# Embedding-phase software pipeline deepened by one step on the Vector and GpSimd queues, and Tensor engine warm-up matmuls reworked and extended to the kernel start

A Trainium2 kernel in raw Bass, reviewed for correctness before it was run.

## The reference

~~~python
import numpy as np
import jax
import jax.numpy as jnp
def _softmax(x, axis=-1):
    return jax.nn.softmax(x, axis=axis)
def _gelu(x):
    return jax.nn.gelu(x, approximate=True)
def _silu(x):
    return jax.nn.silu(x)
def _sigmoid(x):
    return jax.nn.sigmoid(x)
def _layernorm(x, axis=-1, eps=1e-05):
    m = jnp.mean(x, axis=axis, keepdims=True)
    v = jnp.var(x, axis=axis, keepdims=True)
    return (x - m) / jnp.sqrt(v + eps)
def _scatter_add(tgt, idx, src, axis=0):
    return tgt.at[idx].add(src)
def _segment_sum(src, seg, n):
    return jax.ops.segment_sum(src, seg, n)
kernel_name = 'mk_vit_tower_d1_tok_img1024_r4_dc3cf2'
def setup_inputs(seed: int=0):
    np.random.seed(seed)
    _w = jnp.asarray
    def _rec_inputs():
        import jax
        import jax.numpy as jnp
        _rk = jax.random.key(seed)
        x = -0.00016672 + 0.999947 * jax.random.normal(jax.random.fold_in(_rk, 1), (16, 3, 96, 96), jnp.float32)
        return x
    x = _rec_inputs()
    def _L0_tok_setup():
        import jax, jax.numpy as jnp
        import numpy as np
        EPS = 1e-05
        PH = PW = 16
        def _layernorm(x, g, b):
            mu = jnp.mean(x, axis=-1, keepdims=True)
            var = jnp.mean(jnp.square(x - mu), axis=-1, keepdims=True)
            return (x - mu) * jax.lax.rsqrt(var + EPS) * g + b
        key = jax.random.key(seed)
        k1, k2 = jax.random.split(key)
        B, C, H, W_ = (64, 3, 96, 96)
        patch_dim, input_dim = (C * PH * PW, 256)
        img = jax.random.normal(k1, (B, C, H, W_), dtype=jnp.float32)
        W = jax.random.normal(k2, (patch_dim, input_dim), dtype=jnp.float32) * patch_dim ** (-0.5)
        return {'img': img, 'ln1_g': jnp.ones((patch_dim,), jnp.float32), 'ln1_b': jnp.zeros((patch_dim,), jnp.float32), 'W': W, 'b': jnp.zeros((input_dim,), jnp.float32), 'ln2_g': jnp.ones((input_dim,), jnp.float32), 'ln2_b': jnp.zeros((input_dim,), jnp.float32)}
    _L0_tok_all = _L0_tok_setup()
    _L0_tok_in = {k: v for k, v in _L0_tok_all.items() if k in ('ln1_g', 'ln1_b', 'W', 'b', 'ln2_g', 'ln2_b')}
    del _L0_tok_all
    def _L0_attn_setup():
        import jax, jax.numpy as jnp
        import numpy as np
        EMBED_DIM = 256
        NUM_HEADS = 16
        HEAD_DIM = EMBED_DIM // NUM_HEADS
        ALPHA = 1.0
        def _power_law_mask(seq_len, dtype):
            pos = jnp.arange(seq_len)
            delta = pos[None, :] - pos[:, None]
            log_d = jnp.log(jnp.maximum(delta, 0).astype(jnp.float32) + 1.0)
            mask = jnp.where(delta > 0, (-ALPHA * log_d).astype(dtype), jnp.zeros((), dtype))
            mask = jnp.where(delta < 0, jnp.asarray(-jnp.inf, dtype), mask)
            return mask
        key = jax.random.key(seed)
        k1, k2, k3 = jax.random.split(key, 3)
        B, S, D = (2, 512, EMBED_DIM)
        hidden_states = jax.random.normal(k1, (B, S, D), dtype=jnp.float32)
        w_attn = jax.random.normal(k2, (D, 3 * D), dtype=jnp.float32) * D ** (-0.5)
        b_attn = jnp.zeros((3 * D,), dtype=jnp.float32)
        w_proj = jax.random.normal(k3, (D, D), dtype=jnp.float32) * D ** (-0.5)
        b_proj = jnp.zeros((D,), dtype=jnp.float32)
        return {'hidden_states': hidden_states, 'w_attn': w_attn, 'b_attn': b_attn, 'w_proj': w_proj, 'b_proj': b_proj}
    _L0_attn_all = _L0_attn_setup()
    _L0_attn_in = {k: v for k, v in _L0_attn_all.items() if k in ('w_attn', 'b_attn', 'w_proj', 'b_proj')}
    del _L0_attn_all
    def _L0_ffn_setup():
        import jax, jax.numpy as jnp
        import numpy as np
        B, L, D = (4, 128, 256)
        E, TOP_K = (16, 4)
        F = 4 * D
        key = jax.random.key(seed)
        ks = jax.random.split(key, 6)
        scale = 0.02
        return {'x': jax.random.normal(ks[0], (B, L, D), jnp.float32), 'keys': jax.random.normal(ks[1], (E, D), jnp.float32), 'w1': jax.random.normal(ks[2], (E, F, D), jnp.float32) * scale, 'b1': jnp.zeros((E, F), jnp.float32), 'w2': jax.random.normal(ks[3], (E, D, F), jnp.float32) * scale, 'b2': jnp.zeros((E, D), jnp.float32), 'rw': jax.random.normal(ks[4], (E, D), jnp.float32) * scale, 'rb': jnp.zeros((E,), jnp.float32)}
    _L0_ffn_all = _L0_ffn_setup()
    _L0_ffn_in = {k: v for k, v in _L0_ffn_all.items() if k in ('keys', 'w1', 'b1', 'w2', 'b2', 'rw', 'rb')}
    del _L0_ffn_all
    return {'x': x, 'L0_tok_ln1_g': _L0_tok_in['ln1_g'], 'L0_tok_ln1_b': _L0_tok_in['ln1_b'], 'L0_tok_W': _L0_tok_in['W'], 'L0_tok_b': _L0_tok_in['b'], 'L0_tok_ln2_g': _L0_tok_in['ln2_g'], 'L0_tok_ln2_b': _L0_tok_in['ln2_b'], 'L0_attn_w_attn': _L0_attn_in['w_attn'], 'L0_attn_b_attn': _L0_attn_in['b_attn'], 'L0_attn_w_proj': _L0_attn_in['w_proj'], 'L0_attn_b_proj': _L0_attn_in['b_proj'], 'L0_ffn_keys': _L0_ffn_in['keys'], 'L0_ffn_w1': _L0_ffn_in['w1'], 'L0_ffn_b1': _L0_ffn_in['b1'], 'L0_ffn_w2': _L0_ffn_in['w2'], 'L0_ffn_b2': _L0_ffn_in['b2'], 'L0_ffn_rw': _L0_ffn_in['rw'], 'L0_ffn_rb': _L0_ffn_in['rb']}
def reference(x, L0_tok_ln1_g, L0_tok_ln1_b, L0_tok_W, L0_tok_b, L0_tok_ln2_g, L0_tok_ln2_b, L0_attn_w_attn, L0_attn_b_attn, L0_attn_w_proj, L0_attn_b_proj, L0_ffn_keys, L0_ffn_w1, L0_ffn_b1, L0_ffn_w2, L0_ffn_b2, L0_ffn_rw, L0_ffn_rb):
    import jax
    import jax.numpy as jnp
    def _L0_tok_ref(img, ln1_g, ln1_b, W, b, ln2_g, ln2_b):
        import jax, jax.numpy as jnp
        import numpy as np
        EPS = 1e-05
        PH = PW = 16
        def _layernorm(x, g, b):
            mu = jnp.mean(x, axis=-1, keepdims=True)
            var = jnp.mean(jnp.square(x - mu), axis=-1, keepdims=True)
            return (x - mu) * jax.lax.rsqrt(var + EPS) * g + b
        B, C, H, Wd = img.shape
        x = img.reshape(B, C, H // PH, PH, Wd // PW, PW)
        x = jnp.transpose(x, (0, 2, 4, 3, 5, 1))
        x = x.reshape(B, -1, PH * PW * C)
        x = _layernorm(x, ln1_g, ln1_b)
        x = jnp.einsum('bnd,de->bne', x, W) + b
        x = _layernorm(x, ln2_g, ln2_b)
        return x
    def _L0_attn_ref(hidden_states, w_attn, b_attn, w_proj, b_proj):
        import jax, jax.numpy as jnp
        import numpy as np
        EMBED_DIM = 256
        NUM_HEADS = 16
        HEAD_DIM = EMBED_DIM // NUM_HEADS
        ALPHA = 1.0
        def _power_law_mask(seq_len, dtype):
            pos = jnp.arange(seq_len)
            delta = pos[None, :] - pos[:, None]
            log_d = jnp.log(jnp.maximum(delta, 0).astype(jnp.float32) + 1.0)
            mask = jnp.where(delta > 0, (-ALPHA * log_d).astype(dtype), jnp.zeros((), dtype))
            mask = jnp.where(delta < 0, jnp.asarray(-jnp.inf, dtype), mask)
            return mask
        B, S, D = hidden_states.shape
        H, hd = (NUM_HEADS, HEAD_DIM)
        scaling = hd ** (-0.5)
        qkv = hidden_states @ w_attn + b_attn
        q, k, v = jnp.split(qkv, 3, axis=-1)
        q = q.reshape(B, S, H, hd).transpose(0, 2, 1, 3)
        k = k.reshape(B, S, H, hd).transpose(0, 2, 1, 3)
        v = v.reshape(B, S, H, hd).transpose(0, 2, 1, 3)
        scores = jnp.einsum('bhqd,bhkd->bhqk', q, k) * scaling
        scores = scores + _power_law_mask(S, scores.dtype)[None, None]
        attn = jax.nn.softmax(scores, axis=-1)
        out = jnp.einsum('bhqk,bhkd->bhqd', attn, v)
        out = out.transpose(0, 2, 1, 3).reshape(B, S, D)
        out = out @ w_proj + b_proj
        return out
    def _L0_ffn_ref(x, keys, w1, b1, w2, b2, rw, rb):
        import jax, jax.numpy as jnp
        import numpy as np
        B, L, D = (4, 128, 256)
        E, TOP_K = (16, 4)
        F = 4 * D
        diff = x[:, :, None, :] - keys
        dist2 = jnp.sum(diff * diff, axis=-1)
        logits = -dist2 + jnp.einsum('bld,ed->ble', x, rw) + rb
        topv, topi = jax.lax.top_k(logits, TOP_K)
        w = jax.nn.softmax(topv, axis=-1)
        hidden = jax.nn.gelu(jnp.einsum('bld,efd->blef', x, w1) + b1, approximate=False)
        exp_out = jnp.einsum('blef,edf->bled', hidden, w2) + b2
        sel = jnp.take_along_axis(exp_out, topi[..., None], axis=2)
        fused = jnp.sum(w[..., None] * sel, axis=2)
        return fused
    h = _L0_tok_ref(x, L0_tok_ln1_g, L0_tok_ln1_b, L0_tok_W, L0_tok_b, L0_tok_ln2_g, L0_tok_ln2_b)
    h = h + _L0_attn_ref(_layernorm(h, axis=-1), L0_attn_w_attn, L0_attn_b_attn, L0_attn_w_proj, L0_attn_b_proj)
    h = h + _L0_ffn_ref(_layernorm(h, axis=-1), L0_ffn_keys, L0_ffn_w1, L0_ffn_b1, L0_ffn_w2, L0_ffn_b2, L0_ffn_rw, L0_ffn_rb)
    return h
_drawn_inputs = setup_inputs
def setup_inputs(seed=0):
    import zlib
    import numpy as np
    out = dict(_drawn_inputs(seed))
    spreads = {'L0_tok_ln1_g': (1.0, 0.2),
     'L0_tok_ln1_b': (0.0, 0.1),
     'L0_tok_b': (0.0, 0.1),
     'L0_tok_ln2_g': (1.0, 0.2),
     'L0_tok_ln2_b': (0.0, 0.1),
     'L0_attn_b_attn': (0.0, 0.1),
     'L0_attn_b_proj': (0.0, 0.1),
     'L0_ffn_b1': (0.0, 0.277),
     'L0_ffn_b2': (0.0, 0.1),
     'L0_ffn_rb': (0.0, 0.8)}
    factors = {'L0_ffn_rw': 8.0}
    for name, (base, spread) in spreads.items():
        noise = np.random.default_rng([zlib.crc32(name.encode()), seed]).standard_normal(out[name].shape)
        drawn = base * np.exp(spread * noise) if base else spread * noise
        out[name] = jnp.asarray(drawn.astype(out[name].dtype))
    for name, factor in factors.items():
        out[name] = (out[name] * factor).astype(out[name].dtype)
    return out
~~~

## The kernel before

This version passed the check below.

Parts that the change does not touch are left out, as marked.

~~~python
import concourse.bass as bass
from concourse import mybir
from contextlib import ExitStack
import numpy as np
B, C, IMG, PATCH = 16, 3, 96, 16
SIDE = IMG // PATCH
SEQ = SIDE * SIDE
TOK = B * SEQ
P = 128
ROW_TILES = -(-TOK // P)
PAD_TOK = ROW_TILES * P
LAST_ROWS = TOK - (ROW_TILES - 1) * P
PATCH_DIM = C * PATCH * PATCH
PCH = PATCH_DIM // P
D = 256
DCH = D // P
HEADS, HD = 16, 16
HPC = P // HD
SLOT = 64
PAIRS = HEADS // 2
VW = 2 * HD + 2
HALF = TOK // 2
E, TOP_K, F = 16, 4, 1024
FCH = F // P
COPIES = TOK * TOP_K
E_TILES = ROW_TILES
OVERFLOW_TILES = (COPIES - E) // P
TILES = E + OVERFLOW_TILES
SURE_TILES = COPIES // P
RING = 6
SLACK = -TILES % RING
MAX_OVER = E_TILES - 1
WARM_UPS = 5
EPS = 1e-5
W1_COLS = DCH * F + FCH
W_COLS = W1_COLS + FCH * D
AT_W, AT_SLOT, AT_TOK, ROW_W = D, D + TOP_K, D + 2 * TOP_K, D + 2 * TOP_K + 1
AT_LG = PAIRS * VW
AT_POS = AT_LG + 2 * E
GROUPS = [(0, 2), (2, 3), (3, 5)]
CONSTS = {}
_at = 0
for _name, _n in (("ident", P), ("mask", SEQ), ("before", P), ("headmask", HPC), ("iota_e", E), ("base", E),
                  ("over_at", MAX_OVER), ("tri", E * E), ("iota_o", OVERFLOW_TILES), ("pad_tok", 1),
                  ("tok", ROW_TILES), ("row", 1), ("prim_e", E), ("prim_t", E)):
    CONSTS[_name] = (_at, _n)
    _at += _n
CONST_COLS = _at
ROWS = {}
_at = 0
for _name, _n in (("tok_b", D), ("g2", D), ("b2", D), ("proj_b", D), ("rb", E)):
    ROWS[_name] = (_at, _n)
    _at += _n
ROW_COLS = _at
COLS = {}
_at = 0
for _name, _n in (("g1", PCH), ("b1", PCH), ("bqkv", 6)):
    COLS[_name] = (_at, _n)
    _at += _n
COL_COLS = _at
def const_table():
    t = np.zeros((P, CONST_COLS), np.float32)
    def put(name, value):
        at, n = CONSTS[name]
        t[:, at:at + n] = np.asarray(value, np.float32).reshape(-1, n)
    q = np.arange(P)[:, None] % SLOT
    k = np.arange(SEQ)[None, :]
    m = np.where(k > q, -np.log(np.maximum(k - q, 0) + 1.0), 0.0)
    m = np.where(k < q, -1e30, m)
    m[q[:, 0] >= SEQ] = 0.0
    rows = np.arange(P)[:, None]
    put("mask", m)
    put("ident", np.eye(P))
    put("before", rows < rows.T)
    put("headmask", rows // HD == np.arange(HPC)[None, :])
    put("iota_e", np.arange(E))
    put("base", np.arange(E) * E_TILES * P)
# ... lines 78 to 86 left out
def build(nc, x_tok, consts, rows, cols, W, wattn, wproj, keysT, rwT, b2, wexp, out):
# ... lines 88 to 90 left out
    ALU = mybir.AluOpType
    ACT = mybir.ActivationFunctionType
    X = mybir.AxisListType.X
    ctx = ExitStack()
    with ctx:
        def sb(name, shape, dt=fp32):
            return ctx.enter_context(nc.sbuf_tensor(name, shape, dt))
        def sem(name):
            return ctx.enter_context(nc.semaphore(name))
        x_sorted = nc.dram_tensor("x_sorted", (E * E_TILES * P, ROW_W), fp32, kind="Internal").ap()
# ... lines 101 to 114 left out
        wattn_sb = sb("wattn_sb", [P, DCH, 3 * D])
        wproj_sb = sb("wproj_sb", [P, DCH, D])
        keys_sb = sb("keys_sb", [P, DCH, E])
        rw_sb = sb("rw_sb", [P, DCH, E])
# ... lines 119 to 121 left out
        b2_sb = sb("b2_sb", [E, D])
        ones = sb("ones", [P, P])
        half_neg = sb("half_neg", [P, ROW_TILES])
        blank = sb("blank", [P, ROW_W])
# ... lines 126 to 130 left out
        PT = space[:, 0:PAIRS * P].rearrange("p (a n) -> p a n", n=P)
        OT = space[:, 1024:1024 + DCH * PAD_TOK].rearrange("p (c n) -> p c n", c=DCH)
        xaT = space[:, 2304:2304 + DCH * PAD_TOK].rearrange("p (c n) -> p c n", c=DCH)
        QT = xs[:, 0:DCH * PAD_TOK].rearrange("p (c n) -> p c n", c=DCH)
        KT = xs[:, 1280:1280 + DCH * TOK].rearrange("p (c n) -> p c n", c=DCH)
        S = xs[:, 2432:2432 + 2 * HEADS * SEQ].rearrange("p (u a s) -> p u a s", u=2, s=SEQ)
# ... lines 137 to 150 left out
        O = sb("O", [P, HEADS, HD])
        sq = sb("sq", [P, D])
        x2n = sb("x2n", [P, ROW_TILES])
        L = sb("L", [P, ROW_TILES, E])
# ... lines 155 to 160 left out
        M = sb("M", [P, ROW_TILES, E])
# ... lines 162 to 165 left out
        WT = sb("WT", [E, PAD_TOK])
# ... lines 167 to 192 left out
        ps = ctx.enter_context(nc.psum_tensor("ps", [P, 8, 512], fp32))
        x_in = [sem(f"x_in{t}") for t in range(ROW_TILES)]
        const_in, row_in, col_in, W_in, wattn_in, wproj_in, small_in = (
            sem(n) for n in ("const_in", "row_in", "col_in", "W_in", "wattn_in", "wproj_in", "small_in"))
        pad_zero, half_set, warm_set, ones_set, Vz, Pz, OTz, blank_set = (
            sem(n) for n in ("pad_zero", "half_set", "warm_set", "ones_set", "Vz", "Pz", "OTz", "blank_set"))
        dve_step, act_step, pool_step = sem("dve_step"), sem("act_step"), sem("pool_step")
        var_ready = [sem(f"var_ready{i}") for i in range(4)]
# ... lines 201 to 229 left out
        STEPS = B // 2 + 4
# ... lines 231 to 253 left out
        def _(sp):
# ... lines 255 to 263 left out
            sp.dma_start(b2_sb[:, :], b2).then_inc(small_in, 16)
            sp.dma_start(wproj_sb[:, :, :], wproj.rearrange("(c p) n -> p c n", p=P)).then_inc(wproj_in, 16)
            sp.wait_ge(blank_set, 2)
            sp.dma_start(x_sorted.rearrange("(t p) n -> p t n", p=P),
# ... lines 268 to 273 left out
                sp.dma_start(wslot(i)[:, W1_COLS:], wexp[i, :, W1_COLS:]).then_inc(w2_in[i], 16)
            sp.wait_ge(scattered, 16 * ROW_TILES * TOP_K)
            for i in range(RING):
                sp.dma_start(xg[:, i, 0:ROW_W], x_sorted[i * E_TILES * P:(i * E_TILES + 1) * P, :]).then_inc(xg_in[i], 16)
            for t in range(ROW_TILES):
                sp.wait_ge(b2_out, t + 1)
                sp.dma_start(out[t * P:t * P + rows_of(t), :], h[0:rows_of(t), t, :]).then_inc(out_set, 16)
            sp.wait_ge(tables_ready, 1)
            used = sp.value_load(used_i[0:1, 0:1], min_val=SURE_TILES, max_val=TILES)
            def tiles_from(r, k):
                i = r * RING + k
                with sp.If(i < used):
                    e = sp.value_load(tile_ei[0:1, bass.ds(i, 1)], min_val=0, max_val=E - 1)
                    at = sp.value_load(tile_ti[0:1, bass.ds(i, 1)], min_val=0, max_val=E * E_TILES - 1)
                    sp.wait_ge(act_ready, 2 * (i - (RING - 1)))
                    sp.dma_start(wslot(k)[:, 0:W1_COLS], wexp[bass.ds(e, 1), :, 0:W1_COLS].rearrange("o p n -> (o p) n")
                                 ).then_inc(w1_in[k], 16)
                    sp.wait_ge(y_ps, i - (RING - 1))
                    sp.dma_start(wslot(k)[:, W1_COLS:], wexp[bass.ds(e, 1), :, W1_COLS:].rearrange("o p n -> (o p) n")
                                 ).then_inc(w2_in[k], 16)
                    sp.wait_ge(added, 16 * (i - (RING - 1)))
                    sp.dma_start(xg[:, k, 0:ROW_W], x_sorted[bass.ds(at * P, P), :]).then_inc(xg_in[k], 16)
                    if k + 1 < RING:
                        tiles_from(r, k + 1)
            with sp.Fori(1, (TILES + SLACK) // RING) as r:
                tiles_from(r, 0)
        @block.gpsimd
        def _(pool):
            G = nc.gpsimd
            steps = [0]
            def link(ins):
                steps[0] += 1
                ins.then_inc(pool_step, 1)
                pool.wait_ge(pool_step, steps[0])
            G.memset(x[LAST_ROWS:P, ROW_TILES - 1, :], 0.0).then_inc(pad_zero, 1)
            pool.wait_ge(pad_zero, 1)
            G.memset(half_neg[:, :], -0.5).then_inc(half_set, 1)
            G.memset(blank[:, 0:AT_TOK], 0.0).then_inc(blank_set, 1)
            G.memset(Vblk[:, B // 2:, :, :], 0.0).then_inc(Vz, 1)
            def inverse_std(i, t0, t1):
                pool.wait_ge(var_ready[i], t1)
                link(G.tensor_scalar(rstd[i][:, t0:t1], mv[i][:, t0:t1, 1], EPS, None, ALU.add))
                G.tensor_tensor(rstd[i][:, t0:t1], rstd[i][:, t0:t1], half_neg[:, 0:t1 - t0], ALU.pow).then_inc(rstd_ready[i], t1 - t0)
            pool.wait_ge(half_set, 1)
            for s in range(ROW_TILES + 4):
                if s < ROW_TILES:
                    inverse_std(0, s, s + 1)
                if s == 0:
                    pool.wait_ge(const_in, 16)
                    G.tensor_copy(blank[:, AT_TOK:ROW_W].bitcast(u32), K("pad_tok")).then_inc(blank_set, 1)
                if 0 <= s - 3 < ROW_TILES:
                    inverse_std(1, s - 3, s - 2)
                if 0 <= s - 4 < ROW_TILES:
                    inverse_std(2, s - 4, s - 3)
                t = s - 3
                if 0 <= t < ROW_TILES:
                    if t == 0:
                        pool.wait_ge(row_in, 16)
                    pool.wait_ge(h0_ready, t + 1)
                    link(G.tensor_tensor(h[:, t, :], h[:, t, :], R("g2"), ALU.mult))
                    G.tensor_tensor(h[:, t, :], h[:, t, :], R("b2"), ALU.add).then_inc(h_ready, 1)
            pool.wait_ge(xT_ps, ROW_TILES)
            G.memset(OT[:, :, TOK:PAD_TOK], 0.0).then_inc(OTz, 1)
            G.memset(Pr[:, :, :, :], 0.0).then_inc(Pz, 1)
            pool.wait_ge(xa_ready, ROW_TILES)
            G.tensor_tensor(h[:, :, :], h[:, :, :],
                            R("proj_b")[:, None, :].broadcast_to([P, ROW_TILES, D]), ALU.add).then_inc(hb_ready, 1)
            def subtract_max(t):
                pool.wait_ge(mx_ready, t + 1)
                u = t % 2
                G.tensor_tensor(S[:, u, :, :], S[:, u, :, :],
                                mx[:, u, :, None].broadcast_to([P, HEADS, SEQ]), ALU.subtract).then_inc(s_sub, 1)
            def mask_heads(hh):
                return G.tensor_scalar(Kblk[:, 1, B // 2:, hh, :], KT[:, 1, HALF:].rearrange("p (b s) -> p b s", s=SEQ),
                                       K("headmask")[:, hh:hh + 1], None, ALU.mult)
            def inverse_stds(t):
                for t0, t1 in GROUPS:
                    if t == last_attn(t1) + 2:
                        inverse_std(3, t0, t1)
            pool.wait_ge(kt_ready, 4)
            for hh in range(HPC // 2, HPC):
                o = mask_heads(hh)
            o.then_inc(kblk1p, 1)
            for t in range(B // 2):
                subtract_max(t)
                inverse_stds(t)
            pool.wait_ge(blank_out, 16)
            scatter(pool, 0)
            inverse_std(3, *GROUPS[2])
            for t in range(1, ROW_TILES):
                scatter(pool, t)
            pool.wait_ge(out_set, 16 * ROW_TILES)
            pool.wait_ge(out_blank, 16)
            pool.wait_ge(tables_ready, 1)
            used = pool.value_load(used_i[0:1, 0:1], min_val=SURE_TILES, max_val=TILES)
            def add_rows(i, k):
                pool.indirect_dma_start(
                    out=out[:, :], out_offset=bass.IndirectOffsetOnAxis(ap=xg[:, k, AT_TOK:ROW_W].bitcast(u32), axis=0),
                    in_=ysb[:, k % 2, :], in_offset=None, compute_op=ALU.add).then_inc(added, 16)
# ... lines 373 to 385 left out
        def _(act):
            A = nc.scalar
# ... lines 388 to 490 left out
            act.wait_ge(wt_ps, 1)
            A.copy(WT[:, 0:4 * P], ps[0:E, 4, :])
            A.copy(WT[:, 4 * P:PAD_TOK], ps[0:E, 5, 0:P]).then_inc(wt_ready, 1)
            act.wait_ge(tables_ready, 1)
            used = act.value_load(used_i[0:1, 0:1], min_val=SURE_TILES, max_val=TILES)
            def gelu_tile(i, k):
                for half in range(2):
                    act.wait_ge(up_ps, 2 * i + half + 1)
                    for f in range(FCH // 2):
                        fc = half * FCH // 2 + f
                        o = A.activation(hid[:, k % 2, fc, :], ps[:, 2 * (k % 2) + half, f * P:(f + 1) * P], ACT.Gelu,
                                         bias=wslot(k)[:, DCH * F + fc:DCH * F + fc + 1])
                    o.then_inc(act_ready, 1)
            for i in range(RING):
                gelu_tile(i, i)
            def tiles_from(r, k):
                with act.If(r * RING + k < used):
                    gelu_tile(r * RING + k, k)
                    if k + 1 < RING:
                        tiles_from(r, k + 1)
            with act.Fori(1, (TILES + SLACK) // RING) as r:
                tiles_from(r, 0)
        @block.vector
        def _(dve):
            steps = [0]
            def link(ins):
                steps[0] += 1
                ins.then_inc(dve_step, 1)
                dve.wait_ge(dve_step, steps[0])
            V = nc.vector
            V.memset(warm[:, :], 0.0).then_inc(warm_set, 1)
            V.memset(ones[:, :], 1.0).then_inc(ones_set, 1)
            V.memset(Vblk[:, 0:B // 2, :, :], 0.0).then_inc(Vz, 1)
            def rows_stats(i, t0, t1, src, width):
                parts = -(-width // 512)
                n = width // parts
                for t in range(t0, t1):
                    for j in range(parts):
                        o = V.bn_stats(stats[i][:, t, j, :], src(t)[:, j * n:(j + 1) * n])
                link(o)
                for t in range(t0, t1):
                    V.bn_aggr(mv[i][:, t, :], stats[i][:, t, 0:parts, :].rearrange("p a b -> p (a b)")).then_inc(var_ready[i], 1)
            def norm(i, dst, src, t):
                return V.tensor_scalar(dst, src, mv[i][:, t, 0:1], rstd[i][:, t:t + 1], ALU.subtract, ALU.mult)
            for s in range(ROW_TILES + 5):
                if s < ROW_TILES:
                    dve.wait_ge(x_in[s], 16)
                    if s == ROW_TILES - 1:
                        dve.wait_ge(pad_zero, 1)
                    rows_stats(0, s, s + 1, lambda t: x[:, t, :], PATCH_DIM)
                t = s - 1
                if 0 <= t < ROW_TILES:
                    dve.wait_ge(rstd_ready[0], t + 1)
                    dve.wait_ge(var_ready[0], t + 1)
                    norm(0, x[:, t, :], x[:, t, :], t).then_inc(xn_ready, 1)
                if s == 2:
                    dve.wait_ge(col_in, 16)
                    dve.wait_ge(W_in, 16)
                    o = V.tensor_scalar(shiftW[:, :], W_sb[:, 0, :], CL("b1")[:, 0:1], None, ALU.mult)
                    for c in range(1, PCH):
                        link(o)
                        o = V.scalar_tensor_tensor(out=shiftW[:, :], in0=W_sb[:, c, :], scalar=CL("b1")[:, c:c + 1],
                                                   in1=shiftW[:, :], op0=ALU.mult, op1=ALU.add)
                    o.then_inc(shift_ready, 1)
                if s == 3:
                    dve.wait_ge(row_in, 16)
                    dve.wait_ge(brow_ps, 1)
                    V.tensor_tensor(bias_row[:, :], ps[:, 7, 0:D], R("tok_b"), ALU.add).then_inc(brow_ready, 1)
                    dve.wait_ge(brow_ready, 1)
                t = s - 3
                if 0 <= t < ROW_TILES:
                    dve.wait_ge(emb_ps, t + 1)
                    V.tensor_tensor(h[:, t, :], ps[:, emb_bank(t), 0:D], bias_row[:, :], ALU.add).then_inc(emb_out, 1)
                    dve.wait_ge(emb_out, t + 1)
                    rows_stats(1, t, t + 1, lambda t: h[:, t, :], D)
                t = s - 5
                if 0 <= t < ROW_TILES:
                    dve.wait_ge(rstd_ready[2], t + 1)
                    dve.wait_ge(var_ready[2], t + 1)
                    norm(2, xa[:, t, 0:D], h[:, t, :], t).then_inc(xa_ready, 1)
                t = s - 4
                if 0 <= t < ROW_TILES:
                    dve.wait_ge(h_ready, t + 1)
                    rows_stats(2, t, t + 1, lambda t: h[:, t, :], D)
                t = s - 3
                if 0 <= t < ROW_TILES:
                    dve.wait_ge(rstd_ready[1], t + 1)
                    dve.wait_ge(var_ready[1], t + 1)
                    norm(1, h[:, t, :], h[:, t, :], t).then_inc(h0_ready, 1)
            dve.wait_ge(Vz, 2)
            for j in range(2):
                V.memset(Vblk[j * SLOT:(j + 1) * SLOT, :, :, 2 * HD + j], 1.0).then_inc(Vz, 1)
            def mask_heads(c, half, heads=range(HPC)):
                for hh in heads:
                    o = V.tensor_scalar(Kblk[:, c, half * B // 2:(half + 1) * B // 2, hh, :],
                                        KT[:, c, half * HALF:(half + 1) * HALF].rearrange("p (b s) -> p b s", s=SEQ),
                                        K("headmask")[:, hh:hh + 1], None, ALU.mult)
                return o
            def take_v(g):
                dve.wait_ge(v_ps, g + 1)
                V.tensor_copy(Vblk[SLOT:P, 4 * g:4 * g + 4, :, HD:2 * HD].rearrange("p b a n -> p (b a) n"),
                              ps[SLOT:P, v_bank(g), :].rearrange("p (b n) -> p b n", n=HD)).then_inc(v_odd, 1)
            dve.wait_ge(const_in, 16)
            for c in range(DCH):
                dve.wait_ge(kt_ready, c + 1)
                o = mask_heads(c, 0)
            o.then_inc(kblk0, 1)
            take_v(0)
            take_v(1)
            dve.wait_ge(small_in, 16 * 3)
            V.scalar_tensor_tensor(out=kr[:, :, :], in0=keys_sb[:, :, :], scalar=2.0, in1=rw_sb[:, :, :],
                                   op0=ALU.mult, op1=ALU.add)
            V.scalar_tensor_tensor(out=nk2[:, :, :], in0=keys_sb[:, :, :], scalar=-1.0, in1=keys_sb[:, :, :],
                                   op0=ALU.mult, op1=ALU.mult).then_inc(kr_ready, 1)
            V.tensor_copy(xa_tok(slice(0, ROW_TILES)), K("tok")[:, :, None])
            V.memset(cum[:, 0, :], 0.0).then_inc(cum_ready, 1)
            dve.wait_ge(kt_ready, 3)
            mask_heads(0, 1)
            dve.wait_ge(kt_ready, 4)
            mask_heads(1, 1, range(HPC // 2)).then_inc(kblk1, 1)
            take_v(2)
            take_v(3)
            mask = K("mask")[:, None, :].broadcast_to([P, HPC, SEQ])
            def scores(t):
                u = t % 2
                if t >= 2:
                    dve.wait_ge(p_ready, t - 1)
                for c in range(DCH):
                    dve.wait_ge(s_ps, DCH * t + c + 1)
# ... lines 620 to 735 left out
            link(V.tensor_scalar(over_t, over_t, float(E * E_TILES - 1), None, ALU.min))
            V.tensor_scalar(mine[:, :], tile_t[:, :], float(P), K("row"), ALU.mult, ALU.add)
            V.tensor_copy(tile_ei[:, :], tile_e[0:1, :])
            V.tensor_copy(tile_ti[:, :], tile_t[0:1, :])
            V.tensor_scalar(used_i[:, :], oend[0:1, E - 1:E], float(E), None, ALU.add).then_inc(tables_ready, 1)
            for t in range(ROW_TILES):
                dve.wait_ge(b2_ps, t + 1)
                V.tensor_tensor(h[:, t, :], h[:, t, :], ps[:, t % 4, 0:D], ALU.add).then_inc(b2_out, 1)
            dve.wait_ge(tables_ready, 1)
            used = dve.value_load(used_i[0:1, 0:1], min_val=SURE_TILES, max_val=TILES)
            def take_xT(i, k):
                dve.wait_ge(xgT_ps, i + 1)
                V.tensor_copy(xgT[:, k % 2, :, :], ps[:, 4, 0:D].rearrange("p (c n) -> p c n", n=P)).then_inc(xgT_ready, 1)
            def take_y(i, k, at):
                V.scalar_tensor_tensor(out=eqw[:, k % 2, :], in0=xg[:, k, AT_SLOT:AT_TOK], scalar=mine[:, at],
                                       in1=xg[:, k, AT_W:AT_SLOT], op0=ALU.is_equal, op1=ALU.mult).then_inc(dve_step, 1)
                dve.wait_ge(dve_step, steps[0] + 2 * i + 1)
                V.tensor_reduce(wrow[:, k % 2:k % 2 + 1], eqw[:, k % 2, :], X, ALU.add).then_inc(dve_step, 1)
                dve.wait_ge(dve_step, steps[0] + 2 * i + 2)
                dve.wait_ge(y_ps, i + 1)
                V.tensor_scalar(ysb[:, k % 2, :], ps[:, 5 + k % 2, 0:D], wrow[:, k % 2:k % 2 + 1], None, ALU.mult).then_inc(y_ready, 1)
            take_xT(0, 0)
            for i in range(RING):
                take_xT(i + 1, (i + 1) % RING)
                dve.wait_ge(xg_in[i], 16)
                if i >= 2:
                    dve.wait_ge(added, 16 * (i - 1))
                take_y(i, i, slice(i, i + 1))
            def tiles_from(r, k):
                i = r * RING + k
                with dve.If(i < used):
                    with dve.If(i + 1 < used):
                        take_xT(i + 1, (k + 1) % RING)
                    dve.wait_ge(xg_in[k], 16 * (r + 1))
                    dve.wait_ge(added, 16 * (i - 1))
                    take_y(i, k, bass.ds(i, 1))
                    if k + 1 < RING:
                        tiles_from(r, k + 1)
            with dve.Fori(1, (TILES + SLACK) // RING) as r:
                tiles_from(r, 0)
        @block.tensor
        def _(pe):
            mm = nc.tensor.matmul
            tr = nc.tensor.transpose
            pe.wait_ge(const_in, 16)
            def embed(t):
                pe.wait_ge(xT_ready, t + 1)
                if t == 0:
                    pe.wait_ge(gw_ready, 1)
                if t >= 3:
                    pe.wait_ge(emb_out, t - 2)
                for c in range(PCH):
                    o = mm(ps[:, emb_bank(t), 0:D], xT[:, c, t * P:(t + 1) * P], gW[:, c, :], start=(c == 0), stop=(c == PCH - 1))
                o.then_inc(emb_ps, 1)
            for t in range(ROW_TILES):
                pe.wait_ge(xn_ready, t + 1)
                if t >= 2:
                    pe.wait_ge(xT_ready, t - 1)
                for c in range(PCH):
                    o = tr(ps[:, 2 * (t % 2) + c // 3, (c % 3) * P:(c % 3 + 1) * P], x[:, t, c * P:(c + 1) * P], ident)
                o.then_inc(xT_ps, 1)
                if t >= 1:
                    embed(t - 1)
                if t == 1:
                    pe.wait_ge(shift_ready, 1)
                    pe.wait_ge(ones_set, 1)
                    mm(ps[:, 7, 0:D], ones[:, :], shiftW[:, :], start=True, stop=True).then_inc(brow_ps, 1)
            embed(ROW_TILES - 1)
            def rows_T(t):
                pe.wait_ge(xa_ready, t + 1)
                if t == 0:
                    pe.wait_ge(brow_ready, 1)
                if t >= 2:
                    pe.wait_ge(xaT_ready, t - 1)
                for c in range(DCH):
                    o = tr(ps[:, xa_bank(t), c * P:(c + 1) * P], xa[:, t, c * P:(c + 1) * P], ident)
                o.then_inc(xaT_ps, 1)
            def queries_keys(half):
                for m in range(4):
                    n = HALF + (32 * half if m < 2 else 0)
                    for c in range(DCH):
                        o = mm(ps[:, qk_bank(half, m), 0:n], wattn_sb[:, c, m * P:(m + 1) * P],
                               xaT[:, c, half * HALF:half * HALF + n], start=(c == 0), stop=(c == DCH - 1))
                    o.then_inc(qk_ps, 1)
            def values(g):
                for b in range(4 * g, 4 * g + 4):
                    for c in range(DCH):
                        for j in range(2):
                            wv = wattn_sb[:, c, 2 * D:3 * D].rearrange("p (a j n) -> p a j n", j=2, n=HD)[:, :, j, :]
                            o = mm(ps[j * SLOT:(j + 1) * SLOT, v_bank(g), (b % 4) * P:(b % 4 + 1) * P],
                                   xaT[:, c, b * SEQ:b * SEQ + SLOT], wv, start=(c == 0), stop=(c == DCH - 1))
                o.then_inc(v_ps, 1)
            for t in range(3):
                rows_T(t)
            pe.wait_ge(wattn_in, 16)
            pe.wait_ge(xaT_ready, 3)
            pe.wait_ge(emb_out, ROW_TILES)
            queries_keys(0)
            pe.wait_ge(q_ready, 2)
            values(0)
            values(1)
            for t in range(3, ROW_TILES):
                rows_T(t)
            pe.wait_ge(xaT_ready, ROW_TILES)
            queries_keys(1)
            pe.wait_ge(kt_ready, 2)
            values(2)
            values(3)
            def scores(t):
                pe.wait_ge(q_ready, 2 if t < 3 else 4)
# ... lines 846 to 853 left out
                for c in range(DCH):
                    if DCH * t + c >= 3:
                        pe.wait_ge(s_out, DCH * t + c - 2)
                    for j in range(2):
                        b = 2 * t + j
                        o = mm(ps[j * SLOT:(j + 1) * SLOT, scores_bank(t, c), 0:HPC * SEQ],
                               QT[:, c, b * SEQ:b * SEQ + SLOT], Kblk[:, c, b, :, :].rearrange("p a s -> p (a s)"),
                               start=True, stop=True)
                    o.then_inc(s_ps, 1)
            def probs_T(t):
# ... lines 864 to 880 left out
            def attend(t):
# ... lines 882 to 885 left out
                for a in range(PAIRS):
                    for j in range(2):
                        o = mm(ps[j * SLOT:(j + 1) * SLOT, 5, a * VW:(a + 1) * VW],
                               PT[:, a, j * SLOT:(j + 1) * SLOT], Vblk[:, 2 * t + j, a, :], start=True, stop=True)
                o.then_inc(o_ps, 1)
            def out_T(t):
# ... lines 892 to 897 left out
            def project(t0, t1):
# ... lines 899 to 904 left out
                for t in range(t0, t1):
                    for c in range(DCH):
                        o = mm(ps[:, pr_bank(t0), (t - t0) * D:(t - t0 + 1) * D], OT[:, c, t * P:(t + 1) * P], wproj_sb[:, c, :],
                               start=(c == 0), stop=(c == DCH - 1))
                    if t == t1 - 1:
# ... lines 910 to 918 left out
            def logits(t0, t1):
                pe.wait_ge(x2T_ready, t1)
                for t in range(t0, t1):
                    for c in range(DCH):
                        o = mm(ps[:, 5, AT_LG + (t - t0) * E:AT_LG + (t - t0 + 1) * E], xaT[:, c, t * P:(t + 1) * P], kr[:, c, :],
                               start=(c == 0), stop=(c == DCH - 1))
                o.then_inc(lg_ps, t1 - t0)
            def positions(t0, t1):
                pe.wait_ge(m_ready, t1)
                pe.wait_ge(cum_ready, t1)
                at = ps[:, 5, AT_POS:AT_POS + (t1 - t0) * E]
                mm(at, ones[:, :], cum[:, t0:t1, :].rearrange("p t e -> p (t e)"), start=True, stop=False)
                mm(at, K("before"), M[:, t0:t1, :].rearrange("p t e -> p (t e)"), start=False, stop=True).then_inc(pos_ps, t1 - t0)
            def route_small(t):
                for t0, t1 in GROUPS:
                    a = last_attn(t1)
                    if t == a + 4:
                        bank5_free(t)
                        positions(t0, t1)
                    if t == a + 3:
                        bank5_free(t)
                        logits(t0, t1)
            def route(t):
                for t0, t1 in GROUPS:
                    a = last_attn(t1)
                    if t == a + 1:
                        project(t0, t1)
                    if t == a + 2:
                        rows2_T(t0, t1)
            scores(0)
            scores(1)
            pe.wait_ge(kr_ready, 1)
            pe.wait_ge(ones_set, 1)
            for c in range(DCH):
                o = mm(ps[:, 7, 480:480 + E], ones[:, :], nk2[:, c, :], start=(c == 0), stop=(c == DCH - 1))
            o.then_inc(lb_ps, 1)
            for t in range(B // 2):
                probs_T(t)
                if t >= 1:
                    out_T(t - 1)
                if t + 2 < B // 2:
                    scores(t + 2)
                route_small(t)
                attend(t)
                if t == B // 2 - 1:
                    out_T(t)
                    project(*GROUPS[2])
                route(t)
            pe.wait_ge(o_ready, B // 2)
            pe.wait_ge(pos_read, GROUPS[0][1])
            logits(*GROUPS[1])
            pe.wait_ge(lg_read, GROUPS[1][1])
            positions(*GROUPS[1])
            rows2_T(*GROUPS[2])
            pe.wait_ge(pos_read, GROUPS[1][1])
            logits(*GROUPS[2])
            pe.wait_ge(lg_read, GROUPS[2][1])
            positions(*GROUPS[2])
            pe.wait_ge(pos_read, GROUPS[2][1])
            def keep_warm(n):
                for _ in range(n):
                    mm(ps[:, 7, 0:D], ones[:, :], wproj_sb[:, 0, :], start=True, stop=True)
            mm(ps[:, 6, 0:E], ones[:, :], cum[:, ROW_TILES - 1, :], start=True, stop=False)
            mm(ps[:, 6, 0:E], ones[0:LAST_ROWS, :], M[0:LAST_ROWS, ROW_TILES - 1, :], start=False, stop=True).then_inc(cnt_ps, 1)
            keep_warm(1)
            pe.wait_ge(wf_ready, 1)
            for t in range(ROW_TILES):
                o = tr(ps[0:E, 4 + t // 4, (t % 4) * P:(t % 4 + 1) * P], Wf[:, t, :], ident)
            o.then_inc(wt_ps, 1)
            keep_warm(1)
            pe.wait_ge(wt_ready, 1)
            for t in range(ROW_TILES):
                if t >= 4:
                    pe.wait_ge(b2_out, t - 3)
                mm(ps[:, t % 4, 0:D], WT[:, t * P:(t + 1) * P], b2_sb[:, :], start=True, stop=True).then_inc(b2_ps, 1)
            keep_warm(WARM_UPS)
            pe.wait_ge(tables_ready, 1)
            used = pe.value_load(used_i[0:1, 0:1], min_val=SURE_TILES, max_val=TILES)
            def tile_T(i, k, n_in):
                pe.wait_ge(xg_in[k], 16 * n_in)
                for c in range(DCH):
                    o = tr(ps[:, 4, c * P:(c + 1) * P], xg[:, k, c * P:(c + 1) * P], ident)
                o.then_inc(xgT_ps, 1)
            def up(i, k, n_in):
                pe.wait_ge(w1_in[k], 16 * n_in)
                pe.wait_ge(xgT_ready, i + 1)
                for half in range(2):
                    for f in range(FCH // 2):
                        fc = half * FCH // 2 + f
                        for c in range(DCH):
                            o = mm(ps[:, 2 * (k % 2) + half, f * P:(f + 1) * P],
                                   wslot(k)[:, c * F + fc * P:c * F + (fc + 1) * P], xgT[:, k % 2, c, :],
                                   start=(c == 0), stop=(c == DCH - 1))
                    o.then_inc(up_ps, 1)
            def down(i, k, n_in, reuse):
                pe.wait_ge(w2_in[k], 16 * n_in)
                if reuse:
                    pe.wait_ge(y_ready, i - 1)
                for half in range(2):
                    pe.wait_ge(act_ready, 2 * i + half + 1)
                    for f in range(FCH // 2):
                        fc = half * FCH // 2 + f
                        o = mm(ps[:, 5 + k % 2, 0:D], hid[:, k % 2, fc, :], wslot(k)[:, W1_COLS + fc * D:W1_COLS + (fc + 1) * D],
                               start=(fc == 0), stop=(fc == FCH - 1))
                o.then_inc(y_ps, 1)
            tile_T(0, 0, 1)
            pe.wait_ge(b2_out, ROW_TILES)
            up(0, 0, 1)
            for i in range(RING):
                nxt = (i + 1) // RING + 1
                tile_T(i + 1, (i + 1) % RING, nxt)
                down(i, i, 1, i >= 2)
                up(i + 1, (i + 1) % RING, nxt)
            def tiles_from(r, k):
                i = r * RING + k
                nxt = r + 1 if k < RING - 1 else r + 2
                with pe.If(i < used):
                    with pe.If(i + 1 < used):
                        tile_T(i + 1, (k + 1) % RING, nxt)
                    down(i, k, r + 1, True)
                    with pe.If(i + 1 < used):
                        up(i + 1, (k + 1) % RING, nxt)
# ... lines 1041 to 1044 left out
def kernel(**inputs):
# ... lines 1046 to 1063 left out
    for name, v in arrays.items():
        v = con(v)
        fed[f"in_{name}"] = v
        args.append(nc.dram_tensor(f"in_{name}", v.shape, mybir.dt.from_np(v.dtype), kind="ExternalInput").ap())
    args.append(nc.dram_tensor("out_0", (TOK + P, D), mybir.dt.float32, kind="ExternalOutput").ap())
# ... lines 1069 to 1072 left out
~~~

## The change

The embedding add and both layer norms that follow it move one trip later in the Vector and GpSimd loops. The Vector engine can then normalise the next row tile before it waits for the Tensor engine's embedding of an older one. The Tensor engine also runs twelve throwaway matmuls on the `ones` tile while the first inputs load, so that its clock is already up when real work arrives. The later warm-up bursts use the same small `ones` by `ones` matmul, with counts of 2, 2 and 8.

~~~diff
--- before.py
+++ after.py
@@ -29,9 +29,8 @@
 SURE_TILES = COPIES // P
 RING = 6
 SLACK = -TILES % RING
 MAX_OVER = E_TILES - 1
-WARM_UPS = 5
 EPS = 1e-5
 W1_COLS = DCH * F + FCH
 W_COLS = W1_COLS + FCH * D
 AT_W, AT_SLOT, AT_TOK, ROW_W = D, D + TOP_K, D + 2 * TOP_K, D + 2 * TOP_K + 1
@@ -314,19 +313,19 @@
                 pool.wait_ge(var_ready[i], t1)
                 link(G.tensor_scalar(rstd[i][:, t0:t1], mv[i][:, t0:t1, 1], EPS, None, ALU.add))
                 G.tensor_tensor(rstd[i][:, t0:t1], rstd[i][:, t0:t1], half_neg[:, 0:t1 - t0], ALU.pow).then_inc(rstd_ready[i], t1 - t0)
             pool.wait_ge(half_set, 1)
-            for s in range(ROW_TILES + 4):
+            for s in range(ROW_TILES + 5):
                 if s < ROW_TILES:
                     inverse_std(0, s, s + 1)
                 if s == 0:
                     pool.wait_ge(const_in, 16)
                     G.tensor_copy(blank[:, AT_TOK:ROW_W].bitcast(u32), K("pad_tok")).then_inc(blank_set, 1)
-                if 0 <= s - 3 < ROW_TILES:
-                    inverse_std(1, s - 3, s - 2)
                 if 0 <= s - 4 < ROW_TILES:
-                    inverse_std(2, s - 4, s - 3)
-                t = s - 3
+                    inverse_std(1, s - 4, s - 3)
+                if 0 <= s - 5 < ROW_TILES:
+                    inverse_std(2, s - 5, s - 4)
+                t = s - 4
                 if 0 <= t < ROW_TILES:
                     if t == 0:
                         pool.wait_ge(row_in, 16)
                     pool.wait_ge(h0_ready, t + 1)
@@ -531,9 +530,9 @@
                 for t in range(t0, t1):
                     V.bn_aggr(mv[i][:, t, :], stats[i][:, t, 0:parts, :].rearrange("p a b -> p (a b)")).then_inc(var_ready[i], 1)
             def norm(i, dst, src, t):
                 return V.tensor_scalar(dst, src, mv[i][:, t, 0:1], rstd[i][:, t:t + 1], ALU.subtract, ALU.mult)
-            for s in range(ROW_TILES + 5):
+            for s in range(ROW_TILES + 6):
                 if s < ROW_TILES:
                     dve.wait_ge(x_in[s], 16)
                     if s == ROW_TILES - 1:
                         dve.wait_ge(pad_zero, 1)
@@ -551,29 +550,29 @@
                         link(o)
                         o = V.scalar_tensor_tensor(out=shiftW[:, :], in0=W_sb[:, c, :], scalar=CL("b1")[:, c:c + 1],
                                                    in1=shiftW[:, :], op0=ALU.mult, op1=ALU.add)
                     o.then_inc(shift_ready, 1)
-                if s == 3:
+                if s == 4:
                     dve.wait_ge(row_in, 16)
                     dve.wait_ge(brow_ps, 1)
                     V.tensor_tensor(bias_row[:, :], ps[:, 7, 0:D], R("tok_b"), ALU.add).then_inc(brow_ready, 1)
                     dve.wait_ge(brow_ready, 1)
-                t = s - 3
+                t = s - 4
                 if 0 <= t < ROW_TILES:
                     dve.wait_ge(emb_ps, t + 1)
                     V.tensor_tensor(h[:, t, :], ps[:, emb_bank(t), 0:D], bias_row[:, :], ALU.add).then_inc(emb_out, 1)
                     dve.wait_ge(emb_out, t + 1)
                     rows_stats(1, t, t + 1, lambda t: h[:, t, :], D)
-                t = s - 5
+                t = s - 6
                 if 0 <= t < ROW_TILES:
                     dve.wait_ge(rstd_ready[2], t + 1)
                     dve.wait_ge(var_ready[2], t + 1)
                     norm(2, xa[:, t, 0:D], h[:, t, :], t).then_inc(xa_ready, 1)
-                t = s - 4
+                t = s - 5
                 if 0 <= t < ROW_TILES:
                     dve.wait_ge(h_ready, t + 1)
                     rows_stats(2, t, t + 1, lambda t: h[:, t, :], D)
-                t = s - 3
+                t = s - 4
                 if 0 <= t < ROW_TILES:
                     dve.wait_ge(rstd_ready[1], t + 1)
                     dve.wait_ge(var_ready[1], t + 1)
                     norm(1, h[:, t, :], h[:, t, :], t).then_inc(h0_ready, 1)
@@ -776,8 +775,13 @@
         @block.tensor
         def _(pe):
             mm = nc.tensor.matmul
             tr = nc.tensor.transpose
+            def keep_warm(n):
+                for _ in range(n):
+                    mm(ps[:, 7, 0:P], ones[:, :], ones[:, :], start=True, stop=True)
+            pe.wait_ge(ones_set, 1)
+            keep_warm(12)
             pe.wait_ge(const_in, 16)
             def embed(t):
                 pe.wait_ge(xT_ready, t + 1)
                 if t == 0:
@@ -797,9 +801,8 @@
                 if t >= 1:
                     embed(t - 1)
                 if t == 1:
                     pe.wait_ge(shift_ready, 1)
-                    pe.wait_ge(ones_set, 1)
                     mm(ps[:, 7, 0:D], ones[:, :], shiftW[:, :], start=True, stop=True).then_inc(brow_ps, 1)
             embed(ROW_TILES - 1)
             def rows_T(t):
                 pe.wait_ge(xa_ready, t + 1)
@@ -974,25 +977,22 @@
             logits(*GROUPS[2])
             pe.wait_ge(lg_read, GROUPS[2][1])
             positions(*GROUPS[2])
             pe.wait_ge(pos_read, GROUPS[2][1])
-            def keep_warm(n):
-                for _ in range(n):
-                    mm(ps[:, 7, 0:D], ones[:, :], wproj_sb[:, 0, :], start=True, stop=True)
             mm(ps[:, 6, 0:E], ones[:, :], cum[:, ROW_TILES - 1, :], start=True, stop=False)
             mm(ps[:, 6, 0:E], ones[0:LAST_ROWS, :], M[0:LAST_ROWS, ROW_TILES - 1, :], start=False, stop=True).then_inc(cnt_ps, 1)
-            keep_warm(1)
+            keep_warm(2)
             pe.wait_ge(wf_ready, 1)
             for t in range(ROW_TILES):
                 o = tr(ps[0:E, 4 + t // 4, (t % 4) * P:(t % 4 + 1) * P], Wf[:, t, :], ident)
             o.then_inc(wt_ps, 1)
-            keep_warm(1)
+            keep_warm(2)
             pe.wait_ge(wt_ready, 1)
             for t in range(ROW_TILES):
                 if t >= 4:
                     pe.wait_ge(b2_out, t - 3)
                 mm(ps[:, t % 4, 0:D], WT[:, t * P:(t + 1) * P], b2_sb[:, :], start=True, stop=True).then_inc(b2_ps, 1)
-            keep_warm(WARM_UPS)
+            keep_warm(8)
             pe.wait_ge(tables_ready, 1)
             used = pe.value_load(used_i[0:1, 0:1], min_val=SURE_TILES, max_val=TILES)
             def tile_T(i, k, n_in):
                 pe.wait_ge(xg_in[k], 16 * n_in)
~~~

## The check

The check is the build for the chip, then a run in the instruction-level simulator with its race detector on. The run must end, and the outputs must be finite and agree with the reference within bounds. The ways it can end:

A. it passes
B. a data race: two accesses to the same memory (SBUF, PSUM or DRAM) that nothing orders, a PSUM bank conflict among them
C. a semaphore race: a wait that different increments can meet, or an increment or clear that is not ordered with a wait and can change what the wait sees
D. deadlock or hang: instructions wait on each other for ever, whether the build finds the cycle, the simulator stops, or the run times out
E. NaN or inf turns up in an output or on the way
F. wrong values: finite, but they differ from the reference by more than the check allows
G. a read of memory that was never written or still holds another tile's data, or an access out of bounds
H. the build refuses the kernel: no space, an operand or instruction that the hardware rules do not allow, or a check of the builder such as low-precision accumulation
I. the chip stops the program with an error

## The review, before the run

Here TOK = 576, so ROW_TILES = 5, LAST_ROWS = 64, and the tile index t runs from 0 to 4.

**Trip counts.** The Vector loop is now `range(ROW_TILES + 6)`, so s runs 0..10. Its deepest stage, `t = s - 6`, reaches 4 at s = 10. The Pool loop is `range(ROW_TILES + 5)`, so s runs 0..9, and `inverse_std(2, s - 5, s - 4)` reaches tile 4 at s = 9. Every stage still runs five times, so totals for `emb_out`, `h0_ready`, `h_ready`, `xa_ready`, `var_ready` and `rstd_ready` are unchanged. `link` counts itself, so a new order cannot unbalance `dve_step` or `pool_step`.

**Deadlock between Vector and Pool.** This place deserves the least trust.
- **Trip 4, stage 0.** Pool first waits for `var_ready[0]` at 5, which Vector posts at the top of its own s = 4. Vector's norm of tile 3 needs `rstd_ready[0]` at 4, from Pool s = 3.
- **Trip 4, stage 1.** Pool's `inverse_std(1, 0, 1)` needs `var_ready[1]` at 1, posted by Vector after the embed add. Vector's `norm(1, ...)` then needs `rstd_ready[1]` at 1. Pool next waits for `h0_ready` at 1 and posts `h_ready`.
- **Trip 5.** Vector posts `var_ready[1]` = 2, then waits for `h_ready` at 1 from Pool trip 4, posts `var_ready[2]` = 1, then waits for `rstd_ready[1]` at 2. Pool serves stage 1, then stage 2, then waits for `h0_ready` at 2. The orders agree.
- **Trip 6.** The xa norm needs `rstd_ready[2]` at 1, from Pool trip 5.

Later trips repeat this. All the moved stages keep their mutual distances.

**Deadlock with the Tensor engine.** At s = 4 Vector waits for `brow_ps` and `emb_ps` at 1. These need `xn_ready` at 2 and `shift_ready`, both posted by s = 2. `embed(3)` waits for `emb_out` at 1 (Vector s = 4) and comes after the transposes of tile 4 (`xn_ready` at 5, Vector s = 5). Vector asks for `emb_ps` at 4 only at s = 7 and at 5 only at s = 8. No cycle exists.

**PSUM reuse in embedding.** The guard `if t >= 3: pe.wait_ge(emb_out, t - 2)` still frees the bank of tile t-3. The later add makes the Tensor engine wait longer but does not weaken the guard.

**Early `keep_warm(12)` and bank 7.** It reads `ones` after `pe.wait_ge(ones_set, 1)`, and Vector posts that unconditionally near its start. It writes `ps[:, 7, 0:P]`. The next writer shown is the bias-row matmul on the same queue, and matmuls complete in program order (the Trainium skill, "TensorE: Matmul & The Clock Gate"). Vector reads only after `brow_ps`, and `rows_T(0)` still waits for `brow_ready`. The bias-row matmul has `start=True`, so the leftover 128s are overwritten. Removing the second `ones_set` wait is safe because the same queue waited earlier.

**Later warm-ups.** They stand at the same program points and cover columns 0:128 of bank 7 instead of 0:256, a subset of what passed. They no longer read `wproj_sb`. They carry no semaphore. The bias result at 480:496 is outside the written columns, and the position before the first burst, after `pos_read` at 5, is unchanged.

**Aliased buffers.** `xs` and `space` are reused after embedding. Pool's `OT` and `Pr` memsets still follow its whole loop and `xT_ps` at 5. The Vector mask work still follows its whole loop. `rows_T` still follows `embed(ROW_TILES - 1)`. Moving the dependent stages later removes no ordering edge.

**Same-tile hazards.** The embed add is followed by `emb_out`. `norm(1)` waits for `var_ready[1]`, Pool waits for `h0_ready`, and stage 2 waits for `h_ready`. `bias_row` is built at s = 4, before its first use in that trip.

**Build and numerics.** The operands are 128×128 fp32 and the output is 128 columns, within one bank. `keep_warm` is defined before every use, and the only visible use of `WARM_UPS` is gone. The arithmetic on real data is unchanged.

Chances: A 94%, B 2%, C 0.5%, D 1.5%, E 0.3%, F 0.7%, G 0.3%, H 0.5%, I 0.2%.

Forecast: A.

## The result

The version passed the check.

## Which parts matter

Each of these was run through the same check:

- the change without its part at lines 33 to 318 (from `WARM_UPS = 5`) of the kernel before: deadlocked ("DeadlockException: Deadlock detected! / simulate(): machine quiescent with 24 timeline(s) still parked — deadlock: /   core 0 I-1338: parked on SemWait { wait: SyncWait { sync_type: semaphore, id: 129, ant_name: Some("rstd_ready2"), wait_mode: sem_ge_imm, wait_value: Some(5), wait_reg: None }, receive_overhead_ns: 11 }")

## Why

TOK is 576, so ROW_TILES is 5 and t runs 0..4. The change passed, and one run with a part left out decides the first point.

**Trip count of the GpSimd loop.** Its deepest stage is now `inverse_std(2, s - 5, s - 4)`, which reaches tile 4 only at s = 9. With `for s in range(ROW_TILES + 5)`, s runs 0..9, so the five calls raise `rstd_ready[2]` to 5.

The left-out part spans old lines 33 to 318. It covers the `WARM_UPS` constant and the old `for s in range(ROW_TILES + 4)`, while the guards below it stay moved. `WARM_UPS` does not matter there, since `keep_warm(8)` no longer reads it. With the old range, s stops at 8, where this stage handles tile 3, and the semaphore ends at 4.

On Vector, at s = 10, `t = s - 6` is 4 and `dve.wait_ge(rstd_ready[2], t + 1)` asks for 5. The tool names `rstd_ready2` with `wait_value: Some(5)`, which fits exactly.

In code order, Vector's wait stands just before the norm that posts the fifth `xa_ready`. GpSimd, past its loop, comes to `pool.wait_ge(xa_ready, ROW_TILES)`, and no later line shown raises `rstd_ready[2]`. The root is a missing increment rather than a wrong order. The message prints one of 24 parked timelines, so where GpSimd parked is read from the code.

**Trip count of the Vector loop.** `range(ROW_TILES + 6)` gives s = 0..10, which carries `t = s - 6` to 4. Left at +5, tile 4 of `xa` would never be normalised and `xa_ready` would stop at 4 (not run).

**Order between Vector and GpSimd.** In a middle trip Vector posts `var_ready[1]`, runs the older xa norm, waits for `h_ready`, posts `var_ready[2]`, then waits for `rstd_ready[1]`. GpSimd serves stage 1, then stage 2, then waits for `h0_ready`. The `h_ready` that Vector needs in trip 5 comes from GpSimd's trip 4. Both queues moved by one trip, so these distances are unchanged.

**Order with the Tensor engine.** `embed(0)` follows the transposes of tile 1, which need `xn_ready` at 2, posted at s = 2. Vector now asks for it at s = 4. `embed(3)` needs `emb_out` at 1, posted at s = 4, and the transposes before it need `xn_ready` at 5, posted at s = 5. Vector asks for `emb_ps` at 4 only at s = 7.

**Bank 7.** The twelve early matmuls read `ones` behind `pe.wait_ge(ones_set, 1)`. The bias-row matmul follows on the same queue with `start=True`, so the leftovers are overwritten. Vector reads the bank after `brow_ps`, and `rows_T(0)` waits for `brow_ready`. Without the early `ones_set` wait, the matmuls would read `ones` with nothing ordering Vector's memset (not run).

**Not settled.** No run isolates the warm-ups, the Vector shift or the moved GpSimd guards. The Scalar queue is largely left out above, so its part in this phase rests on the pass alone. No timing is shown, so neither the deeper pipeline nor the warm-ups is shown to be faster.

## On a chip

The pass does not show that the warm-up matmuls raise the clock. The Trainium skill's page "TensorE: Matmul & The Clock Gate" says the gate opens after roughly 3.4 µs of sustained activity in a free-running window, so whether twelve early matmuls suffice, and whether the array stays warm until the first transposes, has to be measured on a chip. Nothing shown reports a chip run.

## The review in hindsight

The review forecast A and was right. The deciding step was its paragraph headed "Trip counts", which counted the deepest stage of each loop to the last tile: "`inverse_std(2, s - 5, s - 4)` reaches tile 4 at s = 9". The run with the old range shows that the kernel needs this count, since stopping at s = 8 leaves `rstd_ready[2]` one short and the kernel deadlocks.

The review placed least trust in deadlock between Vector and Pool, which is the pair of queues that failed in that run. Its argument under that heading was about the order of stages inside a trip and from one trip to the next. The failure came from the loop bound, which it had already closed under "Trip counts".

One small gap concerns bank 7. Calling the later bursts "a subset of what passed" covers columns only. A `start=True` matmul clears the written bits of the whole bank on the partition quadrants it writes, so a group at columns 480:496 also has to be finished by then. The version before had the same property, so the conclusion stands.

## What to carry to other kernels

When a stage of a hand-written pipeline moves one trip later, recompute the loop bound on every queue that carries it: unless the last tiles are handled after the loop or inside its last trip, the range must be at least the deepest offset plus the tile count. Then count the semaphore of the deepest stage on the last trip against the largest wait for it. In the run above, guards moved without the bound left `rstd_ready[2]` one increment short, and the kernel deadlocked on the last tile.
